# A change to a kernel

A Trainium2 kernel in raw Bass. Each change is traced through the code before it is run; then its result is given, and at the end why.

## The inputs

The reference program's inputs, by name, type and shape:

~~~text
L0_attn_a_hidden_states: float32 [2, 1024, 128]
L0_attn_a_norm_w: float32 [128]
L0_attn_a_W_in: float32 [128, 512]
L0_attn_a_conv_w: float32 [256, 1, 4]
L0_attn_a_W_x: float32 [256, 96]
L0_attn_a_W_dt: float32 [64, 256]
L0_attn_a_b_dt: float32 [256]
L0_attn_a_A_log: float32 [256, 16]
L0_attn_a_D_param: float32 [256]
L0_attn_a_W_out: float32 [256, 128]
L0_attn_b_W_query: float32 [128, 128]
L0_attn_b_W_key: float32 [128, 128]
L0_attn_b_W_value: float32 [128, 128]
L0_ffn_W1: float32 [128, 512]
L0_ffn_b1: float32 [512]
L0_ffn_quantum_phases: float32 [512]
L0_ffn_quantum_weights_real: float32 [512]
L0_ffn_quantum_weights_imag: float32 [512]
L0_ffn_W2: float32 [512, 128]
L0_ffn_b2: float32 [128]
~~~

## The kernel

This version passes the check below. Parts that the changes do not touch are left out, as marked.

~~~python
from contextlib import ExitStack
import numpy as np
import concourse.bass as bass
from concourse import mybir
ALU = mybir.AluOpType
ACT = mybir.ActivationFunctionType
AX_X = mybir.AxisListType.X
F32 = mybir.dt.float32
BF16 = mybir.dt.bfloat16
P = 128
BATCH, SEQ, D = 2, 1024, 128
TILES = SEQ // P
E, NST, RANK, KCONV = 256, 16, 64, 4
EH = E // P
F = 512
FC = F // P
CH = 512
NCH = SEQ // CH
TPC = CH // P
B3 = 96
SLOTS = 4
STEPS = NST * EH
NPT = 4
QK = float(1.0 / np.sqrt(D))
LN_EPS, RMS_EPS = 1e-5, 1e-6
ROUND = 1.5 * 2.0 ** 23
TWO_PI = 2.0 * np.pi
# ... lines 28 to 31 left out
PI_LO = float(np.nextafter(np.float32(np.pi), np.float32(0)))
ATANH = (2.0000000076817575, 0.6666632164139702, 0.4002459522991947, 0.27965157756134756, 0.28157778314218707)
DA, BB, YY, SIDE = 0, 2, 3, 5
TAIL = 13
def outs(name, k):
    return [(name + "_out", k, h) for h in range(EH)]
def convolved(k, h):
    return [("x", k, h, 0), ("x", k, h, 1)]
ALONE = (
    [("norm", 0, p) for p in range(4)] + [("silu_tables", 0), ("norm", 0, 4), ("turn", 0), ("turn", 1), ("turned", 0), ("turned", 1)]
    + convolved(0, 0) + [("norm", 1, 0), ("x_out", 0, 0)] + convolved(0, 1) + [("x_out", 0, 1), ("z", 0, 0), ("z", 0, 1)] + outs("z", 0)
    + [("exp_tables", 0), ("norm", 1, 1), ("xdb", 0), ("xdb_out", 0), ("dt", 0, 0), ("dt", 0, 1), ("norm", 1, 2)] + outs("dt", 0)
    + [("norm", 1, 3), ("b3", 0), ("tail", 0, 0), ("tail", 0, 1), ("b3_out", 0), ("b3_high", 0), ("norm", 1, 4), ("b3_rest", 0)]
    + [("tail", 0, 2), ("tail", 0, 3), ("turn", 2), ("turn", 3), ("tail", 0, 4), ("b3_mid", 0), ("turned", 2), ("turned", 3)]
    + [("tail", 0, 5), ("b3_low", 0), ("tail", 0, 6), ("silu_tables", 1)] + convolved(1, 0) + [("x_out", 1, 0)] + convolved(1, 1)
    + [("x_out", 1, 1), ("z", 1, 0), ("z", 1, 1)] + outs("z", 1) + [("exp_tables", 1)] + [("tail", 0, p) for p in range(7, TAIL)]
)
BESIDE = [
    [("xdb", 1)],
    [("xdb_out", 1), ("dt", 1, 0), ("dt", 1, 1)],
    outs("dt", 1) + [("b3", 1), ("tail", 1, 0)],
    [("b3_out", 1), ("x", 2, 0, 0), ("tail", 1, 1)],
    [("b3_high", 1), ("x", 2, 0, 1), ("tail", 1, 2)],
    [("x_out", 2, 0), ("x", 2, 1, 0), ("b3_rest", 1), ("tail", 1, 3)],
    [("x", 2, 1, 1), ("b3_mid", 1), ("tail", 1, 4)],
# ... lines 57 to 81 left out
]
def side_use(step):
    name, k = step[:2]
    if name in ("turn", "xdb", "b3"):
        return [(name, k, 1)]
    if name in ("z", "dt") or name == "x" and step[3] == 0:
        return [(f"{name}{step[2]}", k, 1)]
    return []
SIDE_USES = (
    sum((side_use(s) for s in ALONE), [])
    + sum((side_use(s) for n in range(NST + 6) for s in BESIDE[n]), []) + [("out", 0, 1)]
    + sum((side_use(s) for n in range(NST + 6, 2 * NST) for s in BESIDE[n]), []) + [("out", 1, 1)]
    + [("norm2", 0, 2), ("norm3", 0, 2), ("qkv", 0, 6), ("out", 2, 1), ("out", 3, 1),
       ("norm4", 0, 2), ("norm2", 1, 2), ("norm3", 1, 2), ("qkv", 1, 6), ("norm4", 1, 2)]
)
FIRST, DONE = {}, {}
BANK, BEFORE = [], []
# ... lines 99 to 105 left out
NORMS = [("norm1", 0), ("norm1", 1), ("norm2", 0), ("norm3", 0), ("norm4", 0), ("norm2", 1), ("norm3", 1), ("norm4", 1)]
ROOTS = {n: i + min(i, 2) for i, n in enumerate(NORMS)}
FFNS = [("norm2", 0), ("norm4", 0), ("norm2", 1), ("norm4", 1)]
ADDS = [("norm1", 0), ("norm1", 1)] + FFNS
def build(nc, hidden, norm_w, w_in, conv_w, w_x, w_dt, b_dt, a_log, d_param, w_out,
          w_q, w_k, w_v, w1, b1, phases, q_real, q_imag, w2, b2, out):
    with ExitStack() as ctx:
        def sb(name, shape, dt=F32):
            return ctx.enter_context(nc.sbuf_tensor(name, shape, dt))
        def sem(name):
            return ctx.enter_context(nc.semaphore(name))
        x_tok = sb("x_tok", [P, BATCH * TILES, D])
        xn = sb("xn", [P, TILES, D])
# ... lines 119 to 129 left out
        convw_sb = sb("convw_sb", [P, E * KCONV])
# ... lines 131 to 133 left out
        a_sb = sb("a_sb", [P, EH, NST])
# ... lines 135 to 147 left out
        b3 = sb("b3", [B3, BATCH, SEQ], BF16)
        b3_mid = sb("b3_mid", [B3, CH], BF16)
        b3_rest = sb("b3_rest", [B3, CH])
# ... lines 151 to 157 left out
        rstd = sb("rstd", [P, TILES])
        rstd2 = sb("rstd2", [P, TILES])
# ... lines 160 to 178 left out
        def as_slots(t):
            return t.rearrange("p h (s t) -> p (h s) t", t=CH)
        x1 = convw_sb[:, :].rearrange("p (i d) -> p i d", d=D)
        hid, tbuf, turn = as_slots(ebuf[:, :, :]), as_slots(sbuf_[:, :, :]), as_slots(s2buf[:, :, :])
# ... lines 183 to 186 left out
        def qT(b):
            return du[:, b, 0, :]
        def kT(b):
            return du[:, b, 1, :]
        c_dram = nc.dram_tensor("c_scratch", [BATCH, NST, SEQ], F32, kind="Internal").ap()
        ps = ctx.enter_context(nc.psum_tensor("ps", [P, 8, CH], F32))
        x_loaded = [sem(f"x_loaded{b}") for b in range(BATCH)]
        mamba_w_loaded = sem("mamba_w_loaded")
        small_w_loaded = sem("small_w_loaded")
        late_w_loaded = sem("late_w_loaded")
        consts_made = sem("consts_made")
# ... lines 198 to 204 left out
        trig_done = sem("trig_done")
        a_exp = sem("a_exp")
        a_ready = sem("a_ready")
        side_filled = sem("side_filled")
        side_copied = sem("side_copied")
        var_ready = sem("var_ready")
        rstd_guess = sem("rstd_guess")
        xn_ready = sem("xn_ready")
        x_added = sem("x_added")
        wconv_ready = sem("wconv_ready")
        u_ready = sem("u_ready")
        z_ready = sem("z_ready")
        b3_high = sem("b3_high")
        b3_rest_ready = sem("b3_rest_ready")
        b3_mid_ready = sem("b3_mid_ready")
# ... lines 220 to 261 left out
            def __init__(self, eng, s):
                self.eng, self.s, self.n = eng, s, 0
            def add(self, ins):
                ins.then_inc(self.s, 1)
                self.n += 1
            def wait(self):
                self.eng.wait_ge(self.s, self.n)
            def link(self, ins):
                self.add(ins)
                self.wait()
        def is0(v):
            return isinstance(v, int) and v == 0
        x_dram = hidden.rearrange("b (t p) d -> b p t d", p=P)
        out_dram = out.rearrange("b (t p) d -> b p t d", p=P)
        def x_of(b):
            return x_tok[:, b * TILES:(b + 1) * TILES, :]
        def flat(ap):
            return ap.rearrange("p a t -> p (a t)")
        def cols(k):
            return slice(k % NCH * CH, (k % NCH + 1) * CH)
        def b3_full(k):
            return du[0:B3, k // NCH, 0, cols(k)]
        def xT_of(b):
            return xnT[:, b, KCONV - 1:]
# ... lines 286 to 289 left out
        N_SMALL, N_MAMBA, N_LATE = 5, 5, 9
        block = ctx.enter_context(nc.Block())
        @block.sync
        def _(sp):
# ... lines 294 to 298 left out
            sp.dma_start(wout_sb[:, :, :], w_out.rearrange("(p c) d -> p c d", c=EH)).then_inc(mamba_w_loaded, 16)
            sp.dma_start(convw_sb[:, :], conv_w.rearrange("e o k -> (e o k)").partition_broadcast(P)).then_inc(small_w_loaded, 16)
            sp.dma_start(a_sb[:, :, :], a_log.rearrange("(p c) n -> p c n", c=EH)).then_inc(small_w_loaded, 16)
            sp.dma_start(bdt_sb[:, :], b_dt.rearrange("(p c) -> p c", c=EH)).then_inc(small_w_loaded, 16)
            sp.dma_start(dpar_sb[:, :], d_param.rearrange("(p c) -> p c", c=EH)).then_inc(small_w_loaded, 16)
            sp.dma_start(theta[:, :], phases.rearrange("(p c) -> p c", c=FC)).then_inc(small_w_loaded, 16)
            sp.dma_start(x_of(1), x_dram[1]).then_inc(x_loaded[1], 16)
            for dst, src in ((b1_sb, b1), (wr_sb, q_real), (wi_sb, q_imag)):
                sp.dma_start(dst[:, :], src.rearrange("(p c) -> p c", c=FC)).then_inc(late_w_loaded, 16)
            sp.dma_start(b2_sb[:, :], b2.partition_broadcast(P)).then_inc(late_w_loaded, 16)
            sp.dma_start(w1_sb[:, :], w1).then_inc(late_w_loaded, 16)
            sp.dma_start(w2_sb[:, :, :], w2.rearrange("(p c) d -> p c d", c=FC)).then_inc(late_w_loaded, 16)
            for dst, src in ((wq_sb, w_q), (wk_sb, w_k), (wv_sb, w_v)):
                sp.dma_start(dst[:, :], src).then_inc(late_w_loaded, 16)
            for q in range(BATCH * NCH):
                b, c = q // NCH, q % NCH
# ... lines 315 to 328 left out
        def _(pool):
            chain = Chain(pool, pool_chain)
            g = nc.gpsimd
            g.memset(two[:, :], 2.0).then_inc(consts_made, 1)
            chain.link(g.memset(ident[:, :], 0.0))
            g.affine_select(out=ident[:, :], in_=ident[:, :], compare_op=ALU.not_equal, fill=1.0, base=0,
                            pattern=[[-1, P]], channel_multiplier=1).then_inc(consts_made, 1)
            chain.link(g.memset(wb3_sb[:, :, :], 0.0))
            pool.wait_ge(mamba_w_loaded, 16 * N_MAMBA)
            for part in range(3):
                ins = g.tensor_copy(wb3_sb[:, :, 32 * part:32 * part + NST], wx_sb[:, :, RANK:RANK + NST])
            ins.then_inc(wb3_ready, 1)
            chain.link(g.memset(bsel[:, :, :], 0.0))
            for part in range(3):
                ins = g.affine_select(out=bsel[:, :, :], in_=bsel[:, :, :], compare_op=ALU.not_equal, fill=1.0,
                                      base=-32 * part, pattern=[[-1, NST], [0, P]], channel_multiplier=1)
                if part < 2:
                    chain.link(ins)
            ins.then_inc(consts_made, 1)
            def products(q, i, r):
                k = i * (2 * NPT) + (q * STEPS + 2 * r)
                c_row = flat(c_all[:, bass.ds(i * NPT + r, 1), :])
                for h in range(EH):
                    if h == 0 and r % 2 == 0:
                        pool.wait_ge(c_loaded, i * 32 + (16 * (q * NST // 2 + r // 2 + 1)))
                    pool.wait_ge(h_ready, k + (h + 1))
                    if not (q == 0 and is0(i) and r < 2):
                        pool.wait_ge(y_added, k + (h + 1 - SLOTS))
                    if not isinstance(i, int):
                        pool.nop(nofuse=True)
                    sl = (2 * r + h) % SLOTS
                    g.tensor_tensor(prod[:, sl, :], hs[:, sl, :], c_row, ALU.mult).then_inc(prod_ready, 1)
            def key_tile(J, col, first):
                if not first:
                    pool.wait_ge(scores_ready, J)
                if not isinstance(J, int):
                    pool.nop(nofuse=True)
                g.tensor_copy(kstat[:, :], kT(0)[:, bass.ds(col, P)]).then_inc(kstat_ready, 1)
            def add_bias(norm):
                pool.wait_ge(xn_ready, 2 * NORMS.index(norm) + 2)
                b = norm[1]
                g.tensor_tensor(x_of(b), x_of(b), b2_sb[:, :].unsqueeze(1).to_broadcast([P, TILES, D]), ALU.add)\
                    .then_inc(x_added, 1)
            def ffn(ffns):
                for norm in ffns:
                    for v in range(8):
                        U = 8 * FFNS.index(norm) + v
                        sl = U % SLOTS
                        pool.wait_ge(whole_ready, U + 1)
                        g.tensor_tensor(jbuf[:, sl, :], turn[:, sl, :], jbuf[:, sl, :], ALU.subtract).then_inc(part_ready, 1)
            def step(name, k, *args):
                if name == "tail" and k >= NCH and args[0] == 12:
                    b = k // NCH
                    pool.wait_ge(delta_ready, k - NCH + 1)
                    g.tensor_tensor(du[:, b, :, cols(k)], delta[:, b, :, cols(k)], u[:, b, :, cols(k)], ALU.mult).then_inc(du_ready, 1)
            def beside(n):
                for st in BESIDE[n]:
                    step(*st)
            def add_ln(b):
                pool.wait_ge(xn_ready, 2 * b + 2)
                g.tensor_tensor(x_of(b), x_of(b), x1, ALU.add).then_inc(x_added, 1)
            add_ln(0)
            add_ln(1)
            for q in range(NCH):
                for n in range(NST):
                    products(q, n // NPT, n % NPT)
                    beside(NST * q + n)
            add_bias(FFNS[0])
            ffn(FFNS[0:1])
            pool.wait_ge(side_copied, DONE["qkv", 0])
            key_tile(0, 0, True)
            for q in range(NCH, 2 * NCH):
                def tile(i, first):
                    J = i + (q - NCH) * NPT
                    for r in range(NPT):
                        products(q, i, r)
                        if r == 1 and not (q == 2 * NCH - 1 and first == "last"):
                            key_tile(J + 1, i * P + ((q - NCH) * NPT * P + P), False)
# ... lines 407 to 416 left out
        def _(act):
            chain = Chain(act, act_chain)
            s = nc.scalar
            def exp_tables():
                s.preload_act_table_set("natural_log_exp_and_others")
            def silu_sin_tables():
                s.preload_act_table_set("silu_and_others")
            def root(m):
                act.wait_ge(var_ready, m + 1)
                chain.link(s.activation(lnv[:, :], var_eps[:, :], ACT.Ln))
                s.activation(rstd0[:, :], lnv[:, :], ACT.Exp, scale=-0.5).then_inc(rstd_guess, 1)
            def copy_out(use, dsts, rows=P, bias=None, func=None):
                for t, dst in enumerate(dsts):
                    w = FIRST[use] + t
                    act.wait_ge(side_filled, w + 1)
                    src = ps[0:rows, BANK[w], :]
                    if func is not None:
                        s.activation(dst, src, func).then_inc(side_copied, 1)
                    elif bias is None:
                        s.copy(dst, src).then_inc(side_copied, 1)
                    else:
                        s.activation(dst, src, ACT.Identity, bias=bias).then_inc(side_copied, 1)
            def halves(ap):
                return [ap[:, t * CH:(t + 1) * CH] for t in range(2)]
            def norm_copies(norm):
                copy_out(norm, halves(xT_of(norm[1])))
            def step(name, k, *args):
                b = k // NCH
                if name == "norm":
                    if args[0] in (1, 3):
                        root(ROOTS["norm1", k] + args[0] // 2)
                elif name == "turned":
                    copy_out(("turn", k), [xT_of(b)[:, cols(k)]])
                elif name in ("x_out", "z_out"):
                    h = args[0]
                    copy_out((f"{name[0]}{h}", k), [(u if name == "x_out" else zs)[:, b, h, cols(k)]], func=ACT.Silu if k < NCH else None)
                elif name == "silu_tables":
                    silu_sin_tables()
                elif name == "exp_tables":
                    exp_tables()
                elif name == "silu":
                    act.wait_ge(side_copied, DONE["x1", k + 1])
                    silu_sin_tables()
                    s.activation(u[:, b, :, :], u[:, b, :, :], ACT.Silu).then_inc(u_ready, 1)
                    exp_tables()
                elif name == "xdb_out":
                    if k >= NCH:
                        act.wait_ge(c_stored, 16 * (k - NCH + 1))
                    copy_out(("xdb", k), [xdb[:, cols(k)]], rows=RANK + 2 * NST)
                elif name == "dt_out":
                    h = args[0]
                    if k >= NCH:
                        act.wait_ge(du_ready, k - NCH + 1)
                    copy_out((f"dt{h}", k), [ebuf[:, h, cols(k)]], bias=bdt_sb[:, h:h + 1])
                elif name == "b3_out":
                    copy_out(("b3", k), [b3_full(k)], rows=B3)
                elif name == "b3_high":
                    act.wait_ge(side_copied, DONE["b3", k])
                    s.copy(b3[:, b, cols(k)], b3_full(k)).then_inc(b3_high, 1)
                elif name == "b3_mid":
                    act.wait_ge(b3_rest_ready, k + 1)
                    s.copy(b3[32:64, b, cols(k)], b3_rest[32:64, :]).then_inc(b3_mid_ready, 1)
                    s.copy(b3_mid[64:96, :], b3_rest[64:96, :]).then_inc(b3_mid_ready, 1)
                elif name == "tail":
                    softplus(k, *args)
            def softplus(k, p):
# ... lines 483 to 493 left out
                elif p == 3:
                    chain.wait()
                    s.activation(sbuf_[:, :, lo:hi], sbuf_[:, :, lo:hi], ACT.Exp, scale=-1.0).then_inc(e_ready, 1)
                elif p == 5:
                    act.wait_ge(s_ready, k + 1)
                    s.activation(s2buf[:, :, lo:hi], sbuf_[:, :, lo:hi], ACT.Square).then_inc(s2_ready, 1)
            def beside(n):
                for st in BESIDE[n]:
                    step(*st)
            def decays(q, i, r):
                b, c = q // NCH, q % NCH
                k = i * (2 * NPT) + (q * STEPS + 2 * r)
                for h in range(EH):
                    if not (q == 0 and is0(i) and r == 0):
                        act.wait_ge(h_ready, k + (h - 1))
                    s.activation(ps[:, DA + h, :], delta[:, b, h, c * CH:(c + 1) * CH], ACT.Exp,
                                 scale=a_sb[:, h, bass.ds(i * NPT + r, 1)]).then_inc(dA_ready, 1)
                    if c == 0 and not (is0(i) and r == 0):
                        sl = (2 * r + h - 2) % SLOTS
                        s.copy(state[:, bass.ds(i * (2 * NPT) + (2 * r + h - 2), 1)], hs[:, sl, CH - 1:CH])
            def last_states(q):
                for j in range(STEPS - 2, STEPS):
                    act.wait_ge(h_ready, q * STEPS + j + 1)
                    chain.add(s.copy(state[:, j:j + 1], hs[:, j % SLOTS, CH - 1:CH]))
            def mamba_out(q):
                copy_out(("out", q), [y2[:, 0, :]])
            def ffn(ffns):
# ... lines 521 to 524 left out
                def evict(norm, v):
                    U = 8 * FFNS.index(norm) + v
                    act.wait_ge(hid_in_psum, U + 1)
                    if U >= SLOTS:
                        act.wait_ge(q_ready, U - SLOTS + 1)
                    s.activation(hid[:, U % SLOTS, :], ps[:, 5 + v % 2, :], ACT.Identity,
                                 bias=b1_sb[:, v % FC:v % FC + 1]).then_inc(hid_ready, 1)
                def turns(norm, v):
                    U = 8 * FFNS.index(norm) + v
                    act.wait_ge(arg_ready, U + 1)
                    s.activation(turn[:, U % SLOTS, :], tbuf[:, U % SLOTS, :], ACT.Identity, bias=rho_turns[:, v % FC:v % FC + 1],
                                 scale=INV_2PI).then_inc(turns_ready, 1)
                def sine(norm, v):
                    U = 8 * FFNS.index(norm) + v
                    act.wait_ge(part_ready, U + 1)
                    s.activation(sn[:, U % SLOTS, :], jbuf[:, U % SLOTS, :], ACT.Sin, scale=2 * PI_LO).then_inc(sin_ready, 1)
                def relu(norm, v):
                    U = 8 * FFNS.index(norm) + v
                    act.wait_ge(q_ready, U + 1)
                    s.activation(act_sb[:, U % SLOTS, :], act_sb[:, U % SLOTS, :], ACT.Relu).then_inc(act_ready, 1)
# ... lines 545 to 554 left out
            def qkv_copies(b):
                copy_out(("qkv", b), halves(qT(b)) + halves(kT(b)) + [flat(vt[:, 4 * t:4 * t + 4, :]) for t in range(2)])
            def probabilities(J, par, bank, reuse):
                act.wait_ge(negm_ready, J + 1)
                if reuse:
                    act.wait_ge(pT_in_psum, (J - reuse) * 2 + 2)
                    act.wait_ge(rinv_ready, J - reuse + 1)
                s.activation(pm[:, par, :], flat(ps[:, bank:bank + 2, :]), ACT.Exp, bias=negm[:, par:par + 1],
                             scale=QK, accum_out=rsum[:, par:par + 1]).then_inc(probs_ready, 1)
            def pT_copy(J, par, low, high, reuse):
                act.wait_ge(pT_in_psum, J * 2 + 1)
                if reuse:
                    act.wait_ge(attn_out, J - reuse + 1)
                s.copy(flat(pT[:, par, 0:4, :]), ps[:, low, :]).then_inc(pT_low, 1)
                if high is not None:
                    act.wait_ge(pT_in_psum, J * 2 + 2)
                    s.copy(flat(pT[:, par, 4:8, :]), ps[:, high, :]).then_inc(pT_high, 1)
            silu_sin_tables()
            act.wait_ge(trig_args, 1)
            s.activation(trig[:, 4:6, :], trig[:, 0:2, :], ACT.Sin).then_inc(trig_done, 1)
            exp_tables()
            act.wait_ge(small_w_loaded, 16 * N_SMALL)
            s.activation(a_sb[:, :, :], a_sb[:, :, :], ACT.Exp).then_inc(a_exp, 1)
            act.wait_ge(consts_made, 3)
            for st in ALONE:
                step(*st)
            act.wait_ge(a_ready, 1)
            for q in range(NCH):
                act.wait_ge(du_ready, q + 1)
                for n in range(NST):
# ... lines 585 to 597 left out
            for q in range(NCH, 2 * NCH):
                act.wait_ge(du_ready, q + 1)
                def tile(i, first, first_tile):
                    J = i + (q - NCH) * NPT
                    for r in range(NPT):
                        if r == 2:
                            probabilities(J, 0, SIDE, 0 if first else 1)
                        decays(q, i, r)
                        if q > NCH and first_tile and r == 0:
                            last_states(q - 1)
                        if r == 3:
                            pT_copy(J, 0, SIDE, SIDE + 1, 0 if first else 1)
# ... lines 610 to 625 left out
            with act.Fori(0, TILES // 2 - 1) as i:
                for par in range(2):
                    J = i * 2 + (TILES + par)
# ... lines 629 to 636 left out
        def _(dve):
            chain = Chain(dve, dve_chain)
            v_ = nc.vector
            def newton_step(m, dst):
                dve.wait_ge(rstd_guess, m + 1)
                chain.link(v_.tensor_tensor(newton[:, :], rstd0[:, :], rstd0[:, :], ALU.mult))
                chain.link(v_.tensor_tensor(newton[:, :], newton[:, :], var_eps[:, :], ALU.mult))
                chain.link(v_.tensor_scalar(newton[:, :], newton[:, :], -0.5, 1.5, ALU.mult, ALU.add))
                chain.link(v_.tensor_tensor(dst[:, :], rstd0[:, :], newton[:, :], ALU.mult))
            def moments(b):
                xb = x_of(b)
                for t in range(TILES):
                    chain.add(v_.bn_stats(stats[:, t, :], xb[:, t, :]))
                chain.wait()
                for t in range(TILES):
                    chain.add(v_.bn_aggr(mv[:, t, :], stats[:, t, :]))
                chain.wait()
                v_.tensor_scalar(var_eps[:, :], mv[:, :, 1], LN_EPS, None, ALU.add).then_inc(var_ready, 1)
            def normalise(b, dst, scale, signal):
                for t in range(TILES):
                    ins = v_.tensor_scalar(dst[:, t, :], x_of(b)[:, t, :], mv[:, t, 0:1], scale[:, t:t + 1],
                                           ALU.subtract, ALU.mult)
                    if signal and t % 4 == 3:
                        ins.then_inc(xn_ready, 1)
            def layer_norm(norm):
                moments(norm[1])
                newton_step(ROOTS[norm], rstd)
                normalise(norm[1], xn, rstd, True)
            def norm_step(b, p):
                m = ROOTS["norm1", b]
                if p == 0:
                    dve.wait_ge(x_loaded[b], 16)
                    moments(b)
                elif p == 2:
                    newton_step(m, rstd)
                    chain.link(v_.tensor_tensor(newton[:, :], rstd[:, :], rstd[:, :], ALU.mult))
                    chain.link(v_.tensor_tensor(newton[:, :], newton[:, :], mv[:, :, 1], ALU.mult))
                    v_.tensor_scalar(var_eps[:, :], newton[:, :], RMS_EPS, None, ALU.add).then_inc(var_ready, 1)
                elif p == 3:
                    dve.wait_ge(*((x_added, 1) if b else (wconv_ready, 1)))
                    normalise(b, x1, rstd, False)
                elif p == 4:
                    newton_step(m + 1, rstd2)
                    chain.link(v_.tensor_tensor(rstd2[:, :], rstd2[:, :], rstd[:, :], ALU.mult))
                    normalise(b, xn, rstd2, True)
            def step(name, k, *args):
                b = k // NCH
                if name == "norm":
                    norm_step(k, *args)
                elif name == "b3_rest":
                    dve.wait_ge(b3_high, k + 1)
                    if k:
                        dve.wait_ge(b3_ready, k)
                    v_.tensor_tensor(b3_rest[:, :], b3_full(k), b3[:, b, cols(k)], ALU.subtract).then_inc(b3_rest_ready, 1)
                elif name == "b3_low":
                    dve.wait_ge(b3_mid_ready, 2 * k + 2)
                    v_.tensor_tensor(b3[64:96, b, cols(k)], b3_rest[64:96, :], b3_mid[64:96, :], ALU.subtract).then_inc(b3_ready, 1)
                elif name == "tail":
                    softplus(k, *args)
            def softplus(k, p):
                b, lo, hi = k // NCH, cols(k).start, cols(k).stop
                def cut(t):
                    return t[:, :, lo:hi]
# ... lines 700 to 727 left out
            def beside(n):
                for st in BESIDE[n]:
                    step(*st)
            def drive(q, i, r):
                b, c = q // NCH, q % NCH
                for h in range(EH):
                    if h == 0:
                        dve.wait_ge(B_ready, i * NPT + (q * NST + r + 1))
                    if not (q == 0 and is0(i) and r < 2):
                        dve.wait_ge(h_ready, i * (2 * NPT) + (q * STEPS + 2 * r + h + 1 - SLOTS))
                    v_.tensor_tensor(dbu[:, (2 * r + h) % SLOTS, :], ps[:, BB, :], du[:, b, h, c * CH:(c + 1) * CH], ALU.mult)\
                        .then_inc(dbu_ready, 1)
            def scan(q, i, r):
                c = q % NCH
                k = i * (2 * NPT) + (q * STEPS + 2 * r)
                for h in range(EH):
                    sl = (2 * r + h) % SLOTS
                    dve.wait_ge(dbu_ready, k + (h + 1))
                    dve.wait_ge(dA_ready, k + (h + 1))
                    if not (q == 0 and is0(i) and r < 2):
                        dve.wait_ge(prod_ready, k + (h + 1 - SLOTS))
                    initial = 0.0 if c == 0 else state[:, bass.ds(i * (2 * NPT) + (2 * r + h), 1)]
                    v_.tensor_tensor_scan(hs[:, sl, :], ps[:, DA + h, :], dbu[:, sl, :], initial, ALU.mult, ALU.add)\
                        .then_inc(h_ready, 1)
            def first_drive(q):
                dve.wait_ge(du_ready, q + 1)
                drive(q, 0, 0)
            def scan_state(q, i, r):
                if not (isinstance(i, int) and i * NPT + r == NST - 1):
                    drive(q, i + (r + 1) // NPT, (r + 1) % NPT)
                scan(q, i, r)
            def gate(q):
                b, c = q // NCH, q % NCH
                dve.wait_ge(y_added, STEPS * (q + 1))
                if q >= NCH:
                    dve.wait_ge(z_ready, 1)
                for h in range(EH):
                    v_.tensor_tensor(y2[:, h, :], ps[:, YY + h, :], zs[:, b, h, c * CH:(c + 1) * CH], ALU.mult).then_inc(y2_ready, 1)
            def add_mamba(q):
                b, c = q // NCH, q % NCH
                dve.wait_ge(side_copied, DONE["out", q])
                dve.wait_ge(x_added, b + 1)
                xs = flat(x_of(b)[:, TPC * c:TPC * (c + 1), :])
                chain.link(v_.tensor_tensor(xs, y2[:, 0, :], xs, ALU.add))
            def ffn(ffns):
                units = [(norm, v) for norm in ffns for v in range(8)]
                def arg(norm, v):
                    U = 8 * FFNS.index(norm) + v
                    sl, f = U % SLOTS, v % FC
                    dve.wait_ge(hid_ready, U + 1)
                    v_.tensor_scalar(tbuf[:, sl, :], hid[:, sl, :], 0.1, theta[:, f:f + 1], ALU.mult, ALU.add).then_inc(sum_ready, 1)
                def arg_less_theta(norm, v):
                    U = 8 * FFNS.index(norm) + v
                    sl, f = U % SLOTS, v % FC
                    dve.wait_ge(sum_ready, U + 1)
                    v_.tensor_scalar(tbuf[:, sl, :], tbuf[:, sl, :], theta[:, f:f + 1], None, ALU.subtract).then_inc(arg_ready, 1)
                def whole_turns(norm, v):
                    U = 8 * FFNS.index(norm) + v
                    sl = U % SLOTS
                    dve.wait_ge(turns_ready, U + 1)
                    v_.tensor_scalar(jbuf[:, sl, :], turn[:, sl, :], ROUND, ROUND, ALU.add, ALU.subtract).then_inc(whole_ready, 1)
                def quantum(norm, v):
                    U = 8 * FFNS.index(norm) + v
                    sl, f = U % SLOTS, v % FC
                    dve.wait_ge(sin_ready, U + 1)
                    if U >= SLOTS:
                        dve.wait_ge(act_used, U - SLOTS + 1)
                    v_.scalar_tensor_tensor(act_sb[:, sl, :], sn[:, sl, :], coef[:, f:f + 1], hid[:, sl, :], ALU.mult, ALU.add)\
                        .then_inc(q_ready, 1)
                def add_out(norm, t):
                    fi = FFNS.index(norm)
                    dve.wait_ge(act_used, fi * 8 + 4 * t + 4)
                    dve.wait_ge(x_added, ADDS.index(norm) + 1)
                    xs = flat(x_of(norm[1])[:, 4 * t:4 * t + 4, :])
                    v_.tensor_tensor(xs, ps[:, 7 if t == 0 else 0, :], xs, ALU.add).then_inc(out_read, 1)
# ... lines 803 to 818 left out
            def row_max(J, par, bank):
                dve.wait_ge(scores_ready, J + 1)
                v_.tensor_reduce(mx[:, par:par + 1], flat(ps[:, bank:bank + 2, :]), AX_X, ALU.max).then_inc(mx_ready, 1)
                dve.wait_ge(mx_ready, J + 1)
                v_.tensor_scalar(negm[:, par:par + 1], mx[:, par:par + 1], -QK, None, ALU.mult).then_inc(negm_ready, 1)
            def invert_sum(J, par, reuse):
                dve.wait_ge(probs_ready, J + 1)
                if reuse:
                    dve.wait_ge(attn_added, J - reuse + 1)
                v_.reciprocal(rinv[:, par:par + 1], rsum[:, par:par + 1]).then_inc(rinv_ready, 1)
            def add_attention(J, par, bank):
                dve.wait_ge(rinv_ready, J + 1)
                dve.wait_ge(attn_out, J + 1)
                xs = flat(x_tok[:, bass.ds(J, 1), :])
                v_.scalar_tensor_tensor(xs, ps[:, bank, 0:D], rinv[:, par:par + 1], xs, ALU.mult, ALU.add).then_inc(attn_added, 1)
            v_.memset(xnT[:, :, 0:KCONV - 1], 0.0)
            dve.wait_ge(mamba_w_loaded, 16 * N_MAMBA)
            v_.tensor_scalar(win_sb[:, :], win_sb[:, :], normw_sb[:, :], None, ALU.mult).then_inc(win_scaled, 1)
            step(*ALONE[0])
            dve.wait_ge(small_w_loaded, 16 * N_SMALL)
            dve.wait_ge(win_scaled, 1)
            for tap in range(KCONV):
                ins = v_.tensor_tensor(wconv[:, tap, :], win_sb[:, 0:E], convw_sb[:, tap::KCONV], ALU.mult)
            ins.then_inc(wconv_ready, 1)
            kk, r = trig[:, 2, :], trig[:, 3, :]
            chain.link(v_.tensor_scalar(kk, theta[:, :], INV_2PI, ROUND, ALU.mult, ALU.add))
            chain.link(v_.tensor_scalar(kk, kk, ROUND, None, ALU.subtract))
            chain.link(v_.scalar_tensor_tensor(r, kk, -C1, theta[:, :], ALU.mult, ALU.add))
            chain.link(v_.scalar_tensor_tensor(r, kk, -C2, r, ALU.mult, ALU.add))
            chain.link(v_.scalar_tensor_tensor(rho[:, :], kk, -C3, r, ALU.mult, ALU.add))
            chain.link(v_.tensor_scalar(kk, rho[:, :], np.pi / 2, None, ALU.add))
            chain.link(v_.tensor_scalar(r, kk, np.pi, -TWO_PI, ALU.is_gt, ALU.mult))
            chain.link(v_.tensor_tensor(kk, kk, r, ALU.add))
            chain.add(v_.tensor_scalar(rho_turns[:, :], rho[:, :], INV_2PI, None, ALU.mult))
            chain.add(v_.tensor_scalar(trig[:, 0, :], rho[:, :], PI_LO, -PI_LO, ALU.min, ALU.max))
            v_.tensor_scalar(trig[:, 1, :], kk, PI_LO, -PI_LO, ALU.min, ALU.max).then_inc(trig_args, 1)
            dve.wait_ge(a_exp, 1)
            v_.tensor_scalar(a_sb[:, :, :], a_sb[:, :, :], -1.0, None, ALU.mult).then_inc(a_ready, 1)
            for st in ALONE[1:6]:
                step(*st)
            dve.wait_ge(consts_made, 2)
            for h in range(EH):
                v_.tensor_scalar(diag_d[:, h, :], ident[:, :], dpar_sb[:, h:h + 1], None, ALU.mult).then_inc(diag_ready, 1)
            dve.wait_ge(late_w_loaded, 16 * N_LATE)
            dve.wait_ge(trig_done, 1)
            chain.link(v_.tensor_tensor(trig[:, 6, :], trig[:, 5, :], wr_sb[:, :], ALU.mult))
            chain.link(v_.tensor_tensor(trig[:, 7, :], trig[:, 4, :], wi_sb[:, :], ALU.mult))
            chain.link(v_.tensor_tensor(trig[:, 6, :], trig[:, 6, :], trig[:, 7, :], ALU.add))
            chain.link(v_.tensor_tensor(trig[:, 6, :], trig[:, 6, :], wi_sb[:, :], ALU.mult))
            chain.link(v_.tensor_scalar(coef[:, :], trig[:, 6, :], 0.1, None, ALU.mult))
            for st in ALONE[6:]:
                step(*st)
            first_drive(0)
            for q in range(NCH):
                for n in range(NST):
                    scan_state(q, n // NPT, n % NPT)
                    beside(NST * q + n)
# ... lines 876 to 887 left out
            for q in range(NCH, 2 * NCH):
                def tile(i, first, first_tile, last):
                    J = i + (q - NCH) * NPT
                    for r in range(NPT):
                        scan_state(q, NST // NPT - 1 if last else i, r)
                        if q > NCH and first_tile and r == 1:
                            gate(q - 1)
                        if r == 1:
                            row_max(J, 0, SIDE)
                        if r == 2 and not first:
                            add_attention(J - 1, 0, SIDE + 2)
                        if r == 3:
                            invert_sum(J, 0, 0 if first else 1)
# ... lines 901 to 915 left out
            layer_norm(("norm3", 1))
            def turned(J, par):
                dve.wait_ge(pT_in_psum, J * 2 + 2)
                dve.wait_ge(attn_out, J - 1)
                v_.tensor_copy(flat(pT[:, par, 4:8, :]), ps[:, 5, :]).then_inc(pT_high, 1)
                invert_sum(J, par, 2)
            for par in range(2):
                row_max(TILES + par, par, 2 * par)
            with dve.Fori(0, TILES // 2 - 1) as i:
                for par in range(2):
                    J = i * 2 + (TILES + par)
# ... lines 927 to 936 left out
        def _(pe):
            mm = nc.tensor.matmul
            def side_bank(use, t):
                w = FIRST[use] + t
                if BEFORE[w]:
                    pe.wait_ge(side_copied, BEFORE[w])
                return BANK[w]
            def turn_tokens(norm):
                for t in range(2):
                    pe.wait_ge(xn_ready, 2 * NORMS.index(norm) + t + 1)
                    bank = side_bank(norm, t)
                    for i in range(4):
                        ins = nc.tensor.transpose(ps[:, bank, i * P:(i + 1) * P], xn[:, 4 * t + i, :], ident[:, :])
                    ins.then_inc(side_filled, 1)
            def step(name, k, *args):
                b, c = k // NCH, k % NCH
                if name == "turn":
                    pe.wait_ge(xn_ready, NCH * NORMS.index(("norm1", b)) + c + 1)
                    bank = side_bank((name, k), 0)
                    for i in range(TPC):
                        ins = nc.tensor.transpose(ps[:, bank, i * P:(i + 1) * P], xn[:, TPC * c + i, :], ident[:, :])
                    ins.then_inc(side_filled, 1)
                elif name == "x":
                    h, part = args
                    use = (f"x{h}", k)
                    if h == 0 and part == 0:
                        pe.wait_ge(side_copied, DONE["turn", k])
                    bank = BANK[FIRST[use]] if part else side_bank(use, 0)
                    for tap in (2 * part, 2 * part + 1):
                        ins = mm(ps[:, bank, :], wconv_v[:, tap, h, :], xnT[:, b, tap + c * CH:tap + (c + 1) * CH],
                                 start=(tap == 0), stop=(tap == KCONV - 1))
                    if part:
                        ins.then_inc(side_filled, 1)
                elif name == "z":
                    h = args[0]
                    mm(ps[:, side_bank((f"z{h}", k), 0), :], win_v[:, 1, h, :], xT_of(b)[:, cols(k)], start=True, stop=True)\
                        .then_inc(side_filled, 1)
                elif name in ("xdb", "b3"):
                    if name == "xdb":
                        pe.wait_ge(*((u_ready, 1) if k >= NCH else (side_copied, DONE["x1", k])))
                    elif k == 0:
                        pe.wait_ge(wb3_ready, 1)
                    w, rows = (wx_sb, RANK + 2 * NST) if name == "xdb" else (wb3_sb, B3)
                    bank = side_bank((name, k), 0)
                    for h in range(EH):
                        ins = mm(ps[0:rows, bank, :], w[:, h, :], u[:, b, h, cols(k)], start=(h == 0), stop=(h == EH - 1))
                    ins.then_inc(side_filled, 1)
                elif name == "dt":
                    h = args[0]
                    if h == 0:
                        pe.wait_ge(side_copied, DONE["xdb", k])
                    mm(ps[:, side_bank((f"dt{h}", k), 0), :], wdt_v[:, h, :], xdb[0:RANK, cols(k)], start=True, stop=True)\
                        .then_inc(side_filled, 1)
            def beside(n):
                for st in BESIDE[n]:
                    step(*st)
            def b_row(q, i, r):
                b, c = q // NCH, q % NCH
                if not (q == 0 and is0(i) and r == 0):
                    pe.wait_ge(dbu_ready, i * (2 * NPT) + (q * STEPS + 2 * r))
                mm(ps[:, BB, :], flat(bsel[:, bass.ds(i * NPT + r, 1), :]), b3[:, b, c * CH:(c + 1) * CH],
                   start=True, stop=True).then_inc(B_ready, 1)
            def y_sum(q, i, r):
                for h in range(EH):
                    pe.wait_ge(prod_ready, i * (2 * NPT) + (q * STEPS + 2 * r + h + 1))
                    mm(ps[:, YY + h, :], ident[:, :], prod[:, (2 * r + h) % SLOTS, :], start=is0(i) and r == 0, stop=True,
                       skip_group_check=True).then_inc(y_added, 1)
            def y_of_u(q, h):
                b, c = q // NCH, q % NCH
                mm(ps[:, YY + h, :], diag_d[:, h, :], u[:, b, h, c * CH:(c + 1) * CH], start=False, stop=True, skip_group_check=True)
# ... lines 1007 to 1027 left out
            def project_y(q):
                pe.wait_ge(y2_ready, EH * (q + 1))
                if q >= NCH:
                    pe.wait_ge(attn_added, (q - NCH + 1) * NPT)
                bank = side_bank(("out", q), 0)
                for i in range(TPC):
                    for h in range(EH):
                        ins = mm(ps[:, bank, i * D:(i + 1) * D], y2[:, h, i * P:(i + 1) * P], wout_sb[:, h, :],
                                 start=(h == 0), stop=(h == EH - 1), skip_group_check=True)
                ins.then_inc(side_filled, 1)
            def ffn(ffns):
                units = [(norm, v) for norm in ffns for v in range(8)]
                def up(norm, v):
                    U = 8 * FFNS.index(norm) + v
                    f, t = v % FC, v // FC
                    if U >= 2:
                        pe.wait_ge(hid_ready, U - 1)
                    mm(ps[:, 5 + v % 2, :], w1_v[:, f, :], xT_of(norm[1])[:, t * CH:(t + 1) * CH], start=True, stop=True)\
                        .then_inc(hid_in_psum, 1)
                def down(norm, v):
                    fi = FFNS.index(norm)
                    U = 8 * fi + v
                    f, t = v % FC, v // FC
                    pe.wait_ge(act_ready, U + 1)
                    if f == 0 and fi:
                        pe.wait_ge(out_read, 2 * fi + t - 1)
                    for i in range(TPC):
                        ins = mm(ps[:, 7 if t == 0 else 0, i * D:(i + 1) * D], act_sb[:, U % SLOTS, i * P:(i + 1) * P], w2_sb[:, f, :],
                                 start=(f == 0 and i == 0), stop=(f == FC - 1), skip_group_check=True)
                    ins.then_inc(act_used, 1)
# ... lines 1058 to 1065 left out
            def qkv(b):
                pe.wait_ge(side_copied, DONE["norm3", b])
                for j, w in enumerate((wq_sb, wk_sb)):
                    for t in range(2):
                        mm(ps[:, side_bank(("qkv", b), 2 * j + t), :], w[:, :], xT_of(b)[:, t * CH:(t + 1) * CH],
                           start=True, stop=True).then_inc(side_filled, 1)
                for t in range(2):
                    bank = side_bank(("qkv", b), 4 + t)
                    for i in range(4):
                        ins = mm(ps[:, bank, i * D:(i + 1) * D], xT_of(b)[:, (4 * t + i) * P:(4 * t + i + 1) * P], wv_sb[:, :],
                                 start=True, stop=True, skip_group_check=True)
                    ins.then_inc(side_filled, 1)
            def scores(kt, b, bank):
                for t in range(2):
                    ins = mm(ps[:, bank + t, :], kt, qT(b)[:, t * CH:(t + 1) * CH], start=True, stop=True)
                ins.then_inc(scores_ready, 1)
            def turn_probs(J, par, banks, reuse):
                pe.wait_ge(probs_ready, J + 1)
                for t in range(2):
                    if reuse:
                        pe.wait_ge(pT_low if t == 0 else pT_high, J)
                    for i in range(4):
                        ins = nc.tensor.transpose(ps[:, banks + t, i * P:(i + 1) * P], pm[:, par, (4 * t + i) * P:(4 * t + i + 1) * P], ident[:, :])
                    ins.then_inc(pT_in_psum, 1)
            def p_v(J, par, bank, reuse):
                pe.wait_ge(pT_low, J + 1)
                pe.wait_ge(pT_high, J + 1)
                if reuse == 1:
                    pe.wait_ge(rinv_ready, J + 1)
                elif reuse:
                    pe.wait_ge(attn_added, J - reuse + 1)
                for i in range(TILES):
                    ins = mm(ps[:, bank, 0:D], pT[:, par, i, :], vt[:, i, :], start=(i == 0), stop=(i == TILES - 1))
                ins.then_inc(attn_out, 1)
            pe.wait_ge(consts_made, 2)
            pe.wait_ge(mamba_w_loaded, 16 * N_MAMBA)
            pe.wait_ge(win_scaled, 1)
            pe.wait_ge(wconv_ready, 1)
            for st in ALONE:
                step(*st)
            pe.wait_ge(consts_made, 3)
            pe.wait_ge(diag_ready, EH)
            for q in range(NCH):
                for n in range(NST):
                    scan_state(q, n // NPT, n % NPT)
# ... lines 1111 to 1120 left out
            for q in range(NCH, 2 * NCH):
                def tile(i, first, first_tile):
                    J = i + (q - NCH) * NPT
# ... lines 1124 to 1150 left out
            def scores1(j):
                if j >= 2:
                    pe.wait_ge(probs_ready, TILES + j - 1)
                scores(kT(1)[:, j * P:(j + 1) * P], 1, 2 * (j % 2))
# ... lines 1155 to 1163 left out
_INS = ['L0_attn_a_hidden_states', 'L0_attn_a_norm_w', 'L0_attn_a_W_in', 'L0_attn_a_conv_w', 'L0_attn_a_W_x',
# ... lines 1165 to 1167 left out
_OUTS = [((BATCH, SEQ, D), 'float32')]
def kernel(**inputs):
# ... lines 1170 to 1173 left out
    for name in _INS:
        a = np.ascontiguousarray(inputs[name])
        arrays[f"in_{name}_dram"] = a
        args.append(nc.dram_tensor(f"in_{name}_dram", a.shape, mybir.dt.from_np(a.dtype), kind="ExternalInput").ap())
    for i, (shape, dtype) in enumerate(_OUTS):
        args.append(nc.dram_tensor(f"out_{i}_dram", shape, mybir.dt.from_np(np.dtype(dtype)), kind="ExternalOutput").ap())
# ... lines 1180 to 1183 left out
~~~

## The check

Each version is built for the chip and then run in the instruction-level simulator with its race detector on. The run must end, and the outputs must be finite and agree with the reference within bounds. A version can fail by a data race, a semaphore race, a deadlock, NaN or inf, wrong values, a read of memory that it has not written, or a refusal by the build. The simulator fills memory that was never written with NaN and refuses most reads of bytes that still belong to an earlier tile.

## Change 1, to the kernel above

~~~diff
--- before.py
+++ after.py
@@ -37,11 +37,12 @@
     return [(name + "_out", k, h) for h in range(EH)]
 def convolved(k, h):
     return [("x", k, h, 0), ("x", k, h, 1)]
+NORM_FIRST = [("norm", 0, p) for p in range(5)]
+TURN_FIRST = [("turn", 0), ("turn", 1), ("turned", 0), ("turned", 1), ("norm", 0, 5)]
 ALONE = (
-    [("norm", 0, p) for p in range(4)] + [("silu_tables", 0), ("norm", 0, 4), ("turn", 0), ("turn", 1), ("turned", 0), ("turned", 1)]
-    + convolved(0, 0) + [("norm", 1, 0), ("x_out", 0, 0)] + convolved(0, 1) + [("x_out", 0, 1), ("z", 0, 0), ("z", 0, 1)] + outs("z", 0)
+    convolved(0, 0) + [("norm", 1, 0), ("x_out", 0, 0)] + convolved(0, 1) + [("x_out", 0, 1), ("z", 0, 0), ("z", 0, 1)] + outs("z", 0)
     + [("exp_tables", 0), ("norm", 1, 1), ("xdb", 0), ("xdb_out", 0), ("dt", 0, 0), ("dt", 0, 1), ("norm", 1, 2)] + outs("dt", 0)
-    + [("norm", 1, 3), ("b3", 0), ("tail", 0, 0), ("tail", 0, 1), ("b3_out", 0), ("b3_high", 0), ("norm", 1, 4), ("b3_rest", 0)]
+    + [("norm", 1, 3), ("b3", 0), ("tail", 0, 0), ("norm", 1, 4), ("tail", 0, 1), ("b3_out", 0), ("b3_high", 0), ("b3_rest", 0), ("norm", 1, 5)]
     + [("tail", 0, 2), ("tail", 0, 3), ("turn", 2), ("turn", 3), ("tail", 0, 4), ("b3_mid", 0), ("turned", 2), ("turned", 3)]
     + [("tail", 0, 5), ("b3_low", 0), ("tail", 0, 6), ("silu_tables", 1)] + convolved(1, 0) + [("x_out", 1, 0)] + convolved(1, 1)
     + [("x_out", 1, 1), ("z", 1, 0), ("z", 1, 1)] + outs("z", 1) + [("exp_tables", 1)] + [("tail", 0, p) for p in range(7, TAIL)]
@@ -88,7 +89,7 @@
         return [(f"{name}{step[2]}", k, 1)]
     return []
 SIDE_USES = (
-    sum((side_use(s) for s in ALONE), [])
+    sum((side_use(s) for s in TURN_FIRST + ALONE), [])
     + sum((side_use(s) for n in range(NST + 6) for s in BESIDE[n]), []) + [("out", 0, 1)]
     + sum((side_use(s) for n in range(NST + 6, 2 * NST) for s in BESIDE[n]), []) + [("out", 1, 1)]
     + [("norm2", 0, 2), ("norm3", 0, 2), ("qkv", 0, 6), ("out", 2, 1), ("out", 3, 1),
@@ -210,6 +211,7 @@
         var_ready = sem("var_ready")
         rstd_guess = sem("rstd_guess")
         xn_ready = sem("xn_ready")
+        x1_ready = sem("x1_ready")
         x_added = sem("x_added")
         wconv_ready = sem("wconv_ready")
         u_ready = sem("u_ready")
@@ -385,6 +387,7 @@
                 for st in BESIDE[n]:
                     step(*st)
             def add_ln(b):
+                pool.wait_ge(x1_ready, b + 1)
                 pool.wait_ge(xn_ready, 2 * b + 2)
                 g.tensor_tensor(x_of(b), x_of(b), x1, ALU.add).then_inc(x_added, 1)
             add_ln(0)
@@ -569,13 +572,17 @@
                 if high is not None:
                     act.wait_ge(pT_in_psum, J * 2 + 2)
                     s.copy(flat(pT[:, par, 4:8, :]), ps[:, high, :]).then_inc(pT_high, 1)
+            exp_tables()
+            act.wait_ge(consts_made, 1)
+            for st in NORM_FIRST:
+                step(*st)
+            act.wait_ge(small_w_loaded, 16 * N_SMALL)
+            s.activation(a_sb[:, :, :], a_sb[:, :, :], ACT.Exp).then_inc(a_exp, 1)
             silu_sin_tables()
+            for st in TURN_FIRST:
+                step(*st)
             act.wait_ge(trig_args, 1)
             s.activation(trig[:, 4:6, :], trig[:, 0:2, :], ACT.Sin).then_inc(trig_done, 1)
-            exp_tables()
-            act.wait_ge(small_w_loaded, 16 * N_SMALL)
-            s.activation(a_sb[:, :, :], a_sb[:, :, :], ACT.Exp).then_inc(a_exp, 1)
-            act.wait_ge(consts_made, 3)
             for st in ALONE:
                 step(*st)
             act.wait_ge(a_ready, 1)
@@ -652,16 +659,16 @@
                     chain.add(v_.bn_aggr(mv[:, t, :], stats[:, t, :]))
                 chain.wait()
                 v_.tensor_scalar(var_eps[:, :], mv[:, :, 1], LN_EPS, None, ALU.add).then_inc(var_ready, 1)
-            def normalise(b, dst, scale, signal):
+            def normalise(b, dst, scale, signal, every):
                 for t in range(TILES):
                     ins = v_.tensor_scalar(dst[:, t, :], x_of(b)[:, t, :], mv[:, t, 0:1], scale[:, t:t + 1],
                                            ALU.subtract, ALU.mult)
-                    if signal and t % 4 == 3:
-                        ins.then_inc(xn_ready, 1)
+                    if t % every == every - 1:
+                        ins.then_inc(signal, 1)
             def layer_norm(norm):
                 moments(norm[1])
                 newton_step(ROOTS[norm], rstd)
-                normalise(norm[1], xn, rstd, True)
+                normalise(norm[1], xn, rstd, xn_ready, 4)
             def norm_step(b, p):
                 m = ROOTS["norm1", b]
                 if p == 0:
@@ -672,13 +679,13 @@
                     chain.link(v_.tensor_tensor(newton[:, :], rstd[:, :], rstd[:, :], ALU.mult))
                     chain.link(v_.tensor_tensor(newton[:, :], newton[:, :], mv[:, :, 1], ALU.mult))
                     v_.tensor_scalar(var_eps[:, :], newton[:, :], RMS_EPS, None, ALU.add).then_inc(var_ready, 1)
-                elif p == 3:
+                elif p == 5:
                     dve.wait_ge(*((x_added, 1) if b else (wconv_ready, 1)))
-                    normalise(b, x1, rstd, False)
+                    normalise(b, x1, rstd, x1_ready, TILES)
                 elif p == 4:
                     newton_step(m + 1, rstd2)
                     chain.link(v_.tensor_tensor(rstd2[:, :], rstd2[:, :], rstd[:, :], ALU.mult))
-                    normalise(b, xn, rstd2, True)
+                    normalise(b, xn, rstd2, xn_ready, 4)
             def step(name, k, *args):
                 b = k // NCH
                 if name == "norm":
@@ -834,12 +841,14 @@
             v_.memset(xnT[:, :, 0:KCONV - 1], 0.0)
             dve.wait_ge(mamba_w_loaded, 16 * N_MAMBA)
             v_.tensor_scalar(win_sb[:, :], win_sb[:, :], normw_sb[:, :], None, ALU.mult).then_inc(win_scaled, 1)
-            step(*ALONE[0])
+            step(*NORM_FIRST[0])
             dve.wait_ge(small_w_loaded, 16 * N_SMALL)
             dve.wait_ge(win_scaled, 1)
             for tap in range(KCONV):
                 ins = v_.tensor_tensor(wconv[:, tap, :], win_sb[:, 0:E], convw_sb[:, tap::KCONV], ALU.mult)
             ins.then_inc(wconv_ready, 1)
+            for st in NORM_FIRST[1:] + TURN_FIRST:
+                step(*st)
             kk, r = trig[:, 2, :], trig[:, 3, :]
             chain.link(v_.tensor_scalar(kk, theta[:, :], INV_2PI, ROUND, ALU.mult, ALU.add))
             chain.link(v_.tensor_scalar(kk, kk, ROUND, None, ALU.subtract))
@@ -854,8 +863,6 @@
             v_.tensor_scalar(trig[:, 1, :], kk, PI_LO, -PI_LO, ALU.min, ALU.max).then_inc(trig_args, 1)
             dve.wait_ge(a_exp, 1)
             v_.tensor_scalar(a_sb[:, :, :], a_sb[:, :, :], -1.0, None, ALU.mult).then_inc(a_ready, 1)
-            for st in ALONE[1:6]:
-                step(*st)
             dve.wait_ge(consts_made, 2)
             for h in range(EH):
                 v_.tensor_scalar(diag_d[:, h, :], ident[:, :], dpar_sb[:, h:h + 1], None, ALU.mult).then_inc(diag_ready, 1)
@@ -866,7 +873,7 @@
             chain.link(v_.tensor_tensor(trig[:, 6, :], trig[:, 6, :], trig[:, 7, :], ALU.add))
             chain.link(v_.tensor_tensor(trig[:, 6, :], trig[:, 6, :], wi_sb[:, :], ALU.mult))
             chain.link(v_.tensor_scalar(coef[:, :], trig[:, 6, :], 0.1, None, ALU.mult))
-            for st in ALONE[6:]:
+            for st in ALONE:
                 step(*st)
             first_drive(0)
             for q in range(NCH):
@@ -1101,7 +1108,7 @@
             pe.wait_ge(mamba_w_loaded, 16 * N_MAMBA)
             pe.wait_ge(win_scaled, 1)
             pe.wait_ge(wconv_ready, 1)
-            for st in ALONE:
+            for st in TURN_FIRST + ALONE:
                 step(*st)
             pe.wait_ge(consts_made, 3)
             pe.wait_ge(diag_ready, EH)
~~~

### Trace

1. Hunks in order.
- Lists: `NORM_FIRST` (norm 0, p 0..4) and, of `TURN_FIRST`, turn 0/1 and turned 0/1 leave `ALONE`; norm 0 p 5, also in `TURN_FIRST`, is new. In `ALONE`, `("norm", 1, 4)` moves between tail 0 and tail 1, and `("norm", 1, 5)` is new after b3_rest.
- `SIDE_USES` is built from `TURN_FIRST + ALONE`, which feeds `BANK`, `BEFORE`, `FIRST`, `DONE`.
- Semaphore `x1_ready` is added.
- Pool: `add_ln` also waits `x1_ready >= b + 1`.
- Scalar: exp tables, `consts_made >= 1`, `NORM_FIRST`, a_exp, silu/sin tables, `TURN_FIRST`, trig Sin, `ALONE`. The wait `consts_made >= 3` goes.
- Vector: `normalise` takes a semaphore and a period. x1 moves from p 3 to p 5. `NORM_FIRST[1:] + TURN_FIRST` run before the theta arithmetic, and `ALONE` after coef.
- Tensor: walks `TURN_FIRST + ALONE`.

2. Side banks. The old side uses began turn 0, turn 1, x0 0, x1 0, z0 0, z1 0. The new list takes turn 0 and turn 1 from `TURN_FIRST`, and `ALONE` begins with convolved(0, 0), then convolved(0, 1). The sequence is the same: norm and tail entries return `[]` from `side_use`, so moving them shifts no index. Tensor fills in that order. Scalar copies turned 0, turned 1, x_out 0, x_out 1, so the numbers in `DONE` still name the same copies. A bank mismatch is excluded.

3. Roots of batch 0. Vector `moments(0)` raises var_ready to 1. Scalar root(0) waits 1, links Ln, and raises rstd_guess to 1. Vector p 2 waits 1, forms rstd, writes var_eps, and raises var_ready to 2. Root(1) waits 2 and rstd_guess becomes 2, which p 4 awaits. Could var_eps be overwritten while Scalar reads it? p 2 writes after rstd_guess 1, and Ln was linked before that Exp. Could rstd0 be overwritten while newton reads it? Root(1) waits for var_ready 2, issued after linked newton steps. Batch 1 uses m = 2 and 3: var_ready 3 and 4, rstd_guess 3 and 4. `moments(1)` comes after p 4 of batch 0, whose newton chain is linked. The counts fit.

4. Start-up cycles. Scalar's first waits are consts_made 1 (Pool's first instruction), then var_ready 1 and 2. Between these Vector needs mamba_w_loaded, x_loaded[0], small_w_loaded, its own win_scaled and, before var_ready 2, rstd_guess 1 from Scalar's root(0). `TURN_FIRST` on Scalar needs side_filled 1 and 2. Tensor gives them after consts_made 2, wconv_ready and xn_ready 1 and 2, none depending on Scalar work later than root(1). Then Scalar waits trig_args 1. Vector reaches it after norm(0, 5), which waits only `wconv_ready`, its own earlier signal. Vector then waits a_exp, already issued by Scalar, and later trig_done, raised by Scalar after Sin. No cycle.

5. Vector's x1 for batch 0. x1 is a view of convw_sb: 256 * 4 = 1024 floats, and 8 * 128 = 1024. The wconv products read convw_sb, and their last instruction raises wconv_ready. p 5 with b = 0 waits for it. The reads of mv and rstd are of values whose chains were waited at moments and newton_step. p 4 writes only newton and rstd2, so rstd still holds the layer norm scale. With period 8, t = 7 alone increments x1_ready, to 1.

6. Pool's add_ln. It reads x1 and rewrites x_of(0). All readers of x_of(0) on Vector are `moments(0)`, normalise into xn and normalise into x1. xn_ready 2 closes the second and x1_ready 1 the third. Without the new semaphore, xn_ready 2 would now precede x1, so is every add covered? add_ln(1) waits x1_ready 2 and xn_ready 4: the former comes from norm(1, 5), last among batch 1's reads. Yes. The second x1 write waits `x_added >= 1`, so add_ln(0) has finished reading x1. Pool gets there needing only mamba_w_loaded and its own chain. The second x1_ready increment therefore follows the first Pool wait, which leaves no ambiguity.

7. xn reuse. norm(1, 4) writes the one xn buffer while Tensor may still transpose batch 0 from it. Which line orders them? newton_step(3) waits rstd_guess 4. Scalar raises that in ("norm", 1, 3), after turned 0 and turned 1 in `TURN_FIRST`, and those waited side_filled 1 and 2, attached to the last transposes. Both transposes of batch 0 are finished before xn is rewritten. Turns 2 and 3 then wait xn_ready 3 and 4, raised by norm(1, 4) with period 4.

8. Earlier place of norm(1, 4). It sits after tail 0 and before tail 1 on Vector. Its wait rstd_guess 4 needs Scalar's norm(1, 3), which precedes tail 0 there. Root(3) needs var_ready 4, from Vector's norm(1, 2), earlier still. Softplus is partly left out, but whatever tail 0 and 1 exchange, norm(1, 4) asks Scalar only for something before both. Vector's chain total is counted in issue order, so an added link can only raise a later wait's target to cover both. norm(1, 5) waits for Pool alone, already free after step 6. rstd, mv and x_of(1) are untouched by Vector in the printed lines between.

9. The weakened constant wait. Pool raises consts_made at memset of `two` (1), at ident (2) and at bsel (3). Which of these does Scalar read? Printed Scalar lines read neither ident nor bsel; Tensor waits 2 and then 3 itself, Vector waits 2 before diag_d. `two` is covered by 1. Could 1 be met by ident's increment rather than `two`'s? The Trainium skill ("GPSIMD Engine Reference") says a Pool instruction completes when all eight cores are done and each core takes its share in turn, so the later instruction cannot complete ahead of the earlier. Unseen softplus lines could only need a Pool constant from these three.

10. Activation tables. Roots and a_exp use Ln and Exp under `natural_log_exp_and_others`. Copies in turned 0 and turned 1 run under `silu_and_others`; copy is in every set, as the Trainium skill ("ScalarE: Activation LUTs") says. Sin runs with the set it had before, and Silu in x_out and z_out follows before exp_tables. The dropped `silu_tables` entry is thus replaced by the call ahead of `TURN_FIRST`.

11. Scalar's a_sb and trig. `small_w_loaded` still precedes the Exp on a_sb. Vector negates after a_exp. trig_args comes on Vector's last write of the trig rows that Sin reads. trig[:, 0, :] is written one instruction before on the same strict FIFO engine, and the Sin now runs later than before. coef's chain waits trig_done. Nothing new touches trig.

12. xnT for the first convolution. Tensor's x step waits `DONE["turn", 0]`; taps 0..3 read columns 0..514, which are the three zeroed ones and tokens 0..511. Vector's memset precedes every xn_ready, and Tensor's wait on that carries it. The last trip, c = 1, needs turn 1's copy, waited through `DONE["turn", 1]`.

13. Weighing. Nothing found fails on a schedule. The riskiest new access is the late x1 write and Pool's read of it beside the rewrite of x_of; `pool.wait_ge(x1_ready, b + 1)` closes it, with `x_added` guarding the reuse. The reuse of xn is closed by the rstd_guess wait. Remaining doubt lies in the unseen softplus lines and view definitions. The forecast is a pass.

Verdict before the run: it passes the check (chance of passing: 88 in 100).

### Result

The version passed the check.

## Why change 1 passed

A near version failed with a data race:

~~~text
RaceCondition: Single-core race (core 0)
READ(convw_sb) without proper synchronization with prior op WRITE(convw_sb) which is DVE instruction #44, but this READ is only synchronized with DVE instructions through #43.
Prior Instruction I-2010 : DVE TensorScalarPtr wait:S[wconv_ready]>=1 out=[dt.float32@convw_sb_set:[[1024, 128], [1, 128]]] in=[dt.float32@x_tok_set:[[2048, 128], [1, 128]], dt.float32@mv_set:[[16, 128], [1, 1]], dt.float32@rstd_set:[[8, 128], [1, 1]]] op0=AluOpType.subtract reverse0=False op1=AluOpType.mult reverse1=False apply_transpose=False is_tensor_scalar_addr=False is_scalar_tensor_tensor=False is_tensor_tensor_scan=False negate_second_output=False 
[cut]
~~~

From that version to this one:

~~~diff
--- before.py
+++ after.py
@@ -212,4 +212,5 @@
         rstd_guess = sem("rstd_guess")
         xn_ready = sem("xn_ready")
+        x1_ready = sem("x1_ready")
         x_added = sem("x_added")
         wconv_ready = sem("wconv_ready")
@@ -387,4 +388,5 @@
                     step(*st)
             def add_ln(b):
+                pool.wait_ge(x1_ready, b + 1)
                 pool.wait_ge(xn_ready, 2 * b + 2)
                 g.tensor_tensor(x_of(b), x_of(b), x1, ALU.add).then_inc(x_added, 1)
@@ -658,14 +660,14 @@
                 chain.wait()
                 v_.tensor_scalar(var_eps[:, :], mv[:, :, 1], LN_EPS, None, ALU.add).then_inc(var_ready, 1)
-            def normalise(b, dst, scale, signal):
+            def normalise(b, dst, scale, signal, every):
                 for t in range(TILES):
                     ins = v_.tensor_scalar(dst[:, t, :], x_of(b)[:, t, :], mv[:, t, 0:1], scale[:, t:t + 1],
                                            ALU.subtract, ALU.mult)
-                    if signal and t % 4 == 3:
-                        ins.then_inc(xn_ready, 1)
+                    if t % every == every - 1:
+                        ins.then_inc(signal, 1)
             def layer_norm(norm):
                 moments(norm[1])
                 newton_step(ROOTS[norm], rstd)
-                normalise(norm[1], xn, rstd, True)
+                normalise(norm[1], xn, rstd, xn_ready, 4)
             def norm_step(b, p):
                 m = ROOTS["norm1", b]
@@ -680,9 +682,9 @@
                 elif p == 5:
                     dve.wait_ge(*((x_added, 1) if b else (wconv_ready, 1)))
-                    normalise(b, x1, rstd, False)
+                    normalise(b, x1, rstd, x1_ready, TILES)
                 elif p == 4:
                     newton_step(m + 1, rstd2)
                     chain.link(v_.tensor_tensor(rstd2[:, :], rstd2[:, :], rstd[:, :], ALU.mult))
-                    normalise(b, xn, rstd2, True)
+                    normalise(b, xn, rstd2, xn_ready, 4)
             def step(name, k, *args):
                 b = k // NCH
~~~

The easiest place to break was the layer-norm copy `x1`, a view of `convw_sb`. Step `p == 5` now writes it after `p == 4` has normalised `xn` and raised `xn_ready`. In the kernel before the change, `p == 3` wrote `x1` first, so Pool's `pool.wait_ge(xn_ready, 2 * b + 2)` also covered it. After the move that wait ends one write group too early.

The near version had the new order but not the new semaphore. Its message names the write: I-2010, a subtract-then-multiply into `convw_sb` that waits `wconv_ready>=1`. That is the batch 0 copy, and since the wait stands before the loop, the instruction that carries it is t = 0. It is DVE #44, while the read is covered only through #43, which is likely the last `xn` write. The reader is not printed; it is likely Pool's `add_ln(0)`.

In this version the eighth copy raises `x1_ready`, and `pool.wait_ge(x1_ready, b + 1)` makes Pool wait for 1, then 2. In the other direction, batch 1 waits `x_added >= 1` before it rewrites `x1`. The `x1_ready` wait also orders Pool's in-place add to `x_of(b)` behind Vector's last normalising read.

The deciding rule comes from the message: a read on another engine must be synchronised through the prior write, and a semaphore raised by an earlier instruction does not cover a later one. Neither version is shown run on a chip.

The trace in hindsight. The forecast was right. Step 6 decided it: it saw that `xn_ready` 2 now precedes `x1` and named the wait that covers it.

Steps 5 and 6 have false words. Step 5: "p 4 writes only newton and rstd2"; it also writes `xn` through `normalise(b, xn, rstd2, xn_ready, 4)`. Step 6: "All readers of x_of(0) on Vector are" three; `add_mamba`, `add_out`, `add_attention` and the later `layer_norm` moments read it too. `add_mamba` is held by `dve.wait_ge(x_added, b + 1)`.

Step 8 and the end of step 9 rested on left-out softplus lines. The pass settles, for the simulator, the moved norm step and the dropped `consts_made` 3 wait.

To carry over. When a write is moved behind the instruction whose semaphore used to cover it, find each reader on another engine and check that its wait is raised by the moved write, by a later compute instruction or drain of the same engine, or by another engine after its own wait for one of these, and that rewrites of the same buffer wait for those readers.
